# A change to a kernel

A Trainium2 kernel in raw Bass. Each change is traced through the code before it is run; then its result is given, and at the end why.

## The inputs

From the reference program:

~~~python
kernel_name = 'mk_xattn_ffn_d1_seqx_r2_3bbf11'
~~~

The reference program's inputs, by name, type and shape:

~~~text
x: float32 [8, 512, 512]
ctx_1024: float32 [8, 512, 512]
mask_BxS2_bf1: bool [8, 512]
L0_xattn_Wq: float32 [512, 512]
L0_xattn_bq: float32 [512]
L0_xattn_Wk: float32 [512, 512]
L0_xattn_bk: float32 [512]
L0_xattn_Wv: float32 [512, 512]
L0_xattn_bv: float32 [512]
L0_xattn_Wo: float32 [512, 512]
L0_xattn_bo: float32 [512]
L0_ffn_Ws: float32 [512, 8]
L0_ffn_bs: float32 [8]
L0_ffn_W1: float32 [8, 512, 2048]
L0_ffn_b1: float32 [8, 2048]
L0_ffn_W2: float32 [8, 2048, 512]
L0_ffn_b2: float32 [8, 512]
~~~

## The kernel

This version passes the check below. Parts that the changes do not touch are left out, as marked.

~~~python
import itertools
from contextlib import ExitStack
import concourse.bass as bass
from concourse import mybir
F32 = mybir.dt.float32
F32R = mybir.dt.float32r
BF16 = mybir.dt.bfloat16
F16 = mybir.dt.float16
I32 = mybir.dt.int32
U8 = mybir.dt.uint8
ALU = mybir.AluOpType
ACT = mybir.ActivationFunctionType
AX = mybir.AxisListType
P = 128
QUAD = 32
BANK = 512
MASKED = 2.0 ** 100
B, S, D = 8, 512, 512
H, DH = 16, 32
E, F = 8, 2048
N = B * S
K = N // E
DC = D // P
TB = S // P
KT = S // P
NT = N // P
HG = P // DH
GB = H // HG
NG = B * GB
NGEN = 8
NX = 4
NST = 3
NP_ = 10
PAIR = 2
NPAIR = KT // PAIR
NSTAT = 4
NSCORE = NG * KT * HG
AHEAD = 6
ROW_MASK, ROWS_MAX, ROWS_ALL = 3 * DH, 3 * DH + 1, 3 * DH + 3
SCALE = float(DH) ** -0.5
EPS = 1e-5
def raw(ap):
    return ap.bitcast(F32)
class Waiter:
    def __init__(self, engine):
        self.engine = engine
        self.passed = {}
    def wait_ge(self, sem, value):
        if self.passed.get(id(sem), 0) < value:
            self.engine.wait_ge(sem, value)
            self.passed[id(sem)] = value
class Part:
    def __init__(self, engine, step, at, cost, after, line, takes, frees):
        self.engine, self.step, self.at = engine, step, at
        self.busy, self.seen, self.moving = cost if len(cost) == 3 else (*cost, 0.0)
        self.after, self.line = after, line
        self.takes, self.frees = takes, frees
        self.ready = None
class Plan:
    def __init__(self, agenda):
        self.agenda = agenda
        self.parts = {}
        self.lines = {}
    def add(self, engine, step, at, after=(), line=None, takes=None, frees=None, cost=None):
        line = (engine, line or step[0])
        part = Part(engine, step, at + LAG.get(line, 0), cost or COST[engine][step[0]], after, line, takes, frees)
        self.parts[(engine,) + step] = part
        self.lines.setdefault(line, []).append(part)
    def run(self):
# ... lines 70 to 79 left out
        def startable(part):
# ... lines 81 to 88 left out
            if part.takes:
# ... lines 90 to 93 left out
                if kind in HELD:
                    n = taken[kind] - HELD[kind]
                    if n >= len(returned[kind]):
                        return None
                    if n >= 0:
# ... lines 99 to 104 left out
        moved = 0.0
        left = len(self.parts)
        while left:
            best = None
            for engine in a.order:
                able = []
                for line in lines_of[engine]:
                    if head[line] < len(self.lines[line]):
                        part = self.lines[line][head[line]]
                        start = startable(part)
# ... lines 115 to 161 left out
    def add(self, *step):
        self.steps.append(step)
# ... lines 164 to 176 left out
    def give_bank(self, key, i):
        self.bank[key] = (i, self.bank_uses[i], self.bank_fills[i])
        self.bank_uses[i] += 1
        if key[0] != "att":
            self.bank_fills[i] += 1
    def take_bank(self, key):
        i = next(k for k in self.bank_order if k not in self.bank_open)
        self.bank_order.remove(i)
        self.bank_order.append(i)
        if i in self.bank_late:
            self.flush()
        self.give_bank(key, i)
        return i
    def put_late(self, key, step):
        self.bank_late[self.bank[key][0]] = step
        self.later.append(step)
    def take_slot(self, key):
        i = self.slot_turn % NX
        self.slot_turn += 1
        self.slot[key] = i
        self.slot_before[key] = self.slot_holder[i]
        self.slot_holder[i] = key
        self.slot_loads[i] += 1
        self.load_no[key] = self.slot_loads[i]
        if key[0] == "residual":
            self.residuals[i] += 1
            self.residual_no[key[1:]] = self.residuals[i]
    def take_ln(self, key):
        self.ln_turn[key] = self.ln_turns
        self.ln_turns += 1
    def load(self, kind, b, t):
        self.add("first", kind, t)
        self.slot["load", kind, b, t] = t
    def stats(self, b, t):
        self.take_ln(("x", b, t))
        self.add("stats", b, t)
    def project(self, w, g, i):
        key = ("proj", w, g)
        if i == 0:
            self.bank_open.add(self.take_bank(key))
        self.add("proj", w, g, i)
        if i == DC - 1:
            bank = self.bank[key][0]
            self.bank_open.discard(bank)
            self.bank_order.remove(bank)
            self.bank_order.append(bank)
            self.put_late(key, ("proj_lo", w, g))
    def with_bank(self, *step):
        self.take_bank(step)
        self.add(*step)
    def max_of(self, g, h, t):
        key = ("max", g, h, t)
        self.with_bank(*key)
        self.put_late(key, ("sum", g, h, t))
    def max_rows(self, g):
        self.with_bank("rows", g)
        self.put_late(("rows", g), ("rows_lo", g))
# ... lines 234 to 313 left out
ENGINES = ("pe", "act", "dve", "pool", "sync")
COST = {
# ... lines 316 to 333 left out
UNDER_WAY, POOL_WAKE = 0.63, 0.52
STATISTICS = (1.020, 1.10)
LOOK = 0.03531
HELD = {"max": 3, "score": 2}
LAG = {
# ... lines 339 to 346 left out
K_AT = ((-0.90864, 0.55258), (0.61054, 0.66684), (0.32282, 0.60109), (-0.16392, -0.06662))
Q_AT = ((0.57995, 0.61005), (0.66339, 1.0318), (0.59153, 0.6359), (-0.0893, 0.59079))
MAX_AT = ((-0.55297, 0.64095), (0.29419, 0.38826), (-0.12355, 0.53628), (-0.0328, 0.05514))
ROWS_AT, RECIP_AT, RDEN_AT, OSPLIT_AT, ATT_AT = -10.45384, 13.14954, 1.23202, -19.1984, 0.75786
SPAN = {
# ... lines 352 to 356 left out
def spread(span, k, n):
    return span[0] + (span[1] - span[0]) * (k + 0.5) / n
# ... lines 359 to 362 left out
    def tile_at(kind, b, t):
        group, *span = SPAN[kind]
        return GB * b + group + spread(span, t, TB)
# ... lines 366 to 372 left out
    def slot_done(key):
        was, *at = a.slot_before[key]
        if was == "wo":
            return [("act", "wsplit", "o", at[0]), ("dve", "wsplit", "o", at[0])]
        if was == "load" and at[0] == "c":
            return [("act", "csplit", *at[1:]), ("dve", "csplit_lo", *at[1:])]
        if was == "load":
            return [("pe", "turn", *at[1:])]
        if was == "residual":
            return [("pe", "route", *at), ("sync", "x1_norm", *at)]
        return []
# ... lines 384 to 390 left out
    def ln_done(key):
        n = lns.index(key) - NSTAT
        if n < 0:
            return []
        was, *at = lns[n]
        return [("dve", "norm" if was == "x" else "x1_norm", *at)]
# ... lines 397 to 402 left out
        i, before = g - 2, (g - 2) % GB
# ... lines 404 to 458 left out
            def at(kind):
                return tile_at(kind, b, t)
# ... lines 461 to 475 left out
            def at(kind):
                return tile_at(kind, b, t)
# ... lines 478 to 517 left out
def attention_moe_kernel(nc, x, ctx_T, mask, Wq, bq, Wk, bk, Wv, bv, Wo, bo,
                         Ws, bs, W1, b1_T, W2, b2, out, hn_rows, mask_rows, qk_rows):
    ROW = hn_rows.shape[1]
    assert x.shape == (B, S, D) and ctx_T.shape == (B, D, S) and W1.shape == (E, D, F)
    x_tok = x.rearrange("b s d -> (b s) d")
    out_tok = out.rearrange("b s d -> (b s) d")
    W_IN = {"q": Wq, "k": Wk, "v": Wv}
    agenda = attention_agenda()
    with ExitStack() as top:
        def sem(name):
            return top.enter_context(nc.semaphore(name))
        def sb(scope, name, shape, dt=F32):
            return scope.enter_context(nc.sbuf_tensor(name, shape, dt))
        ps_gen = [top.enter_context(nc.psum_tensor(f"ps_gen{i}", [P, BANK], F32)) for i in range(NGEN)]
# ... lines 532 to 576 left out
        FB = 2 * P
        NPIECE = F // FB
        NF = F // P
        TT = K // P
        PIECES = E * NPIECE
        NR = 3
        A_N, B_N = QUAD, K // QUAD
        TOK0 = N // 2
        FIRST, REST = (0, 1), tuple(range(2, E))
        BITS = {FIRST: 3, REST: 2}
        SHIFTS = {g: list(range(30 - BITS[g], -1, -BITS[g])) for g in (FIRST, REST)}
# ... lines 588 to 596 left out
        after = sb(p3, "after", [P, P], BF16)
        tok = sb(p3, "tok", [P, NT], F16)
        dig_a = sb(p3, "dig_a", [P, A_N], F16)
        dig_b = sb(p3, "dig_b", [P, B_N], F16)
        count_of = sb(p3, "count_of", [P, 8], I32)
        shift_of = {g: sb(p3, f"shift_of{len(g)}", [P, len(SHIFTS[g])], I32) for g in (FIRST, REST)}
        sb(p3, "pad4", [P, 96])
        offsets = {g: sb(p3, f"offsets{len(g)}", [P, len(SHIFTS[g]), 1 << BITS[g]], I32) for g in (FIRST, REST)}
        hT = [[sb(p3, f"hT_{k}{i}", [P, DC, K], F32R) for k in ("hi", "lo")] for i in range(2)]
        gel = [sb(p3, f"gel{i}", [P, K]) for i in range(2)]
# ... lines 607 to 623 left out
        low_i = sb(p3, "low_i", [P, E, NT], I32)
        high_i = sb(p3, "high_i", [P, E, NT], I32)
        low_h = sb(p3, "low_h", [P, E, NT], F16)
        high_h = sb(p3, "high_h", [P, E, NT], F16)
        hot_a = sb(p3, "hot_a", [P, NT * 2 * A_N], F16)
        hot_b = sb(p3, "hot_b", [P, NT * 2 * B_N], F16)
        gelu_seen = sb(p3, "gelu_seen", [P, 1])
        p3.close()
# ... lines 632 to 668 left out
        s_probs_store = sem("s_probs_store")
        s_tables, s_offsets, s_sel = sem("s_tables"), sem("s_offsets"), sem("s_sel")
        s_asked, s_counted = sem("s_asked"), sem("s_counted")
        s_marked, s_totalled, s_totals, s_ranked = sem("s_marked"), sem("s_totalled"), sem("s_totals"), sem("s_ranked")
        s_hot, s_listed, s_idx = sem("s_hot"), sem("s_listed"), sem("s_idx")
        s_w1_in = [sem(f"s_w1_in{i}") for i in range(NR)]
        s_w2_in = [sem(f"s_w2_in{i}") for i in range(NR)]
# ... lines 676 to 684 left out
        def ps(*key):
            return ps_gen[agenda.bank[key][0]]
        def full(*key):
            i, _, fill = agenda.bank[key]
            return s_full[i], fill + 1
        def drained(*key):
            i, use, _ = agenda.bank[key]
            return s_drained[i], use + 1
        def free(*key):
            i, use, _ = agenda.bank[key]
            return s_drained[i], use
        def full_sem(*key):
            return s_full[agenda.bank[key][0]]
        def drained_sem(*key):
            return s_drained[agenda.bank[key][0]]
        W_NO = {"k": 0, "q": 4, "v": 8, "o": 12}
        def tile_in(kind, b, t):
            slot = agenda.slot["load", kind, b, t]
            return v_sb[:, slot, :] if (kind, b) == ("c", 0) else x_in[slot][:, :]
        def tile_landed(kind, b, t):
            if b == 0:
                return s_first_in[kind][t], 16
            key = ("load", kind, b, t)
            return s_x_in[agenda.slot[key]], 16 * agenda.load_no[key]
        def residual_slot(b, t):
            return agenda.slot["residual", b, t]
        def hn_tile(b, t):
            if b == B - 1 and t < TB - 2:
                return p_ring[t][:, :]
            if (b, t) == (B - 1, TB - 2):
                return bo_b[:, :]
            if (b, t) == (B - 1, TB - 1):
                return hnT[:, :, :].rearrange("p c t -> p (c t)")
            return x_in[residual_slot(b, t)][:, :]
        def normalised(b, t):
            return drained("out", b, t) if b == B - 1 else (s_norm_x1, b * TB + t + 1)
        def stage_of(w, c):
            if w == "o":
                return x_in[agenda.slot["wo", c]]
            return p_ring[(W_NO[w] + c) % NP_]
        def staged(w, c):
            if w == "o":
                return s_x_in[agenda.slot["wo", c]], 16 * agenda.load_no["wo", c]
            n = W_NO[w] + c
            return s_w_in[n % NP_], 16 * (n // NP_ + 1)
        def stat_slot(key):
            return agenda.ln_turn[key] % NSTAT
        def mask_rows_put(g):
            return len({i // GB for i in range(g % NST, g + 1, NST)})
        def hnT_of(n):
            return hnT if n < NT - TB else v_sb[:, n - (NT - TB), :].rearrange("p (c t) -> p c t", c=DC)
        def wide_rt(t):
            return t[:, :].rearrange("p (t a) -> p t a", a=1).to_broadcast([P, TB, E])
        PICKS = 7
        PICK_ROWS = {"k": ((0, 1), (2,)), "q": ((0, 2), (1,))}
        picks = qst[2][:, :, :].rearrange("p a (h r d) -> p a h r d", r=HG, d=DH)
        def pick(w, part, h):
            return qst[2][:, 2 * "kq".index(w) + part, h * P:(h + 1) * P]
        def picked_all():
            return full("pick", "q", HG - 1)
        def stacked(g):
            return g // NST + (1 if g % NST else 0)
        def stack_of(w, g):
            return (qst if w == "q" else kst)[g % NST]
        def bias_of(w, g):
            b, c4 = divmod(g, GB)
            return bias_q[:, b, c4:c4 + 1] if w == "q" else bias_cols[:, DC + c4:DC + c4 + 1]
        def kept(w, g, part):
            return qk_rows["qk".index(w), g % 2, part]
        def kept_rows(w, g, part):
            return kept(w, g, part).rearrange("(h d) s -> d h s", d=DH)
        x1_stored = [(s_x1_store[i], 16 * agenda.residuals[i]) for i in range(NX)]
        hn_stored = [(s_hn_store[i], 16 * agenda.residuals[i]) for i in range(NX)] + [(s_probs_store, 16 * B)]
        projections_done = [full("proj", "q", NG - 1), full("proj", "k", NG - 1), full("v", B - 1, TB - 1)]
        def round_at(i):
            return i - 2 if 2 <= i < 2 + len(SHIFTS[REST]) else None
        MARK_AT = 2 + len(SHIFTS[REST])
        HOT_AT = {0: (1,), MARK_AT + 3: (2, 3), MARK_AT + 7: (4, 5), MARK_AT + 11: (6, 7)}
        def rounds_before(group):
            return 0 if group == FIRST else len(SHIFTS[FIRST])
        def pairs_of(group):
            return [(e0, e0 + 1) for e0 in group[::2]]
        def listed_before(exps):
            return {0: 0, 1: 1, 2: 2, 4: 3, 6: 4}[exps[0]]
        EARLY = 2
        def w1_landed(n):
            return s_w1_in[n % NR], 16 * (n // NR + 1)
        def w2_landed(n):
            return s_w2_in[n % NR], 16 * (n // NR + 1)
        def w1_split(n):
            return (s_split_early, 2 * n + 1) if n < EARLY else (s_split, 4 * (n - EARLY) + 2)
        def w2_split(n):
            return (s_split_early, 2 * n + 2) if n < EARLY else (s_split, 4 * (n - EARLY) + 4)
        order = [(ex, j) for ex in range(E) for j in range(NF)]
        TAIL = 4
        BODY = len(order) - TAIL
        def gel_of(m):
            return gel_tail[m - BODY - 2] if m >= BODY + 2 else gel_s[m % 2]
        def three(psum, pairs, e):
            n = len(pairs)
            for i, ((wh, wl), (mh, ml)) in enumerate(pairs):
                e.matmul(psum, lhsT=wh, rhs=mh, start=(i == 0), stop=False)
                e.matmul(psum, lhsT=wh, rhs=ml, start=False, stop=False)
                last = e.matmul(psum, lhsT=wl, rhs=mh, start=False, stop=(i == n - 1))
            return last
        def sync_program(e):
            on = Waiter(e)
            def load_piece(n):
                ex, j = divmod(n, NPIECE)
                r = n % NR
                if n >= NR:
                    on.wait_ge(*w2_split(n - NR))
                e.dma_start(w1_raw[r][:, :, :], W1[ex, :, j * FB:(j + 1) * FB].rearrange("(c p) f -> p c f", p=P)
                            ).then_inc(s_w1_in[r], 16)
                e.dma_start(w2_raw[r][:, :, :], W2[ex, j * FB:(j + 1) * FB, :].rearrange("(c p) d -> p c d", p=P)
                            ).then_inc(s_w2_in[r], 16)
            def load_b2(ex):
                k = ex % 2
                if ex >= 2:
                    on.wait_ge(s_yb, TT * (ex - 1))
                e.dma_start(b2_b[k][:, :], b2[ex:ex + 1, :].to_broadcast([P, D])).then_inc(s_b2[k], 16)
            for kind, *at in agenda.order["sync"]:
                if kind == "first":
# ... lines 808 to 810 left out
                elif kind == "small":
                    e.dma_start(ws_sb[:, :, 0:E], Ws.rearrange("(c p) n -> p c n", p=P)).then_inc(s_small_in, 16)
                    e.dma_start(bs_b[:, :], bs.rearrange("(a n) -> a n", a=1).to_broadcast([P, E])).then_inc(s_small_in, 16)
                    e.dma_start(bo_b[:, :], bo.rearrange("(a n) -> a n", a=1).to_broadcast([P, D])).then_inc(s_small_in, 16)
                elif kind == "bias_in":
                    for n, v in enumerate((bq, bk, bv)):
# ... lines 817 to 841 left out
                elif kind == "mask_row":
# ... lines 843 to 846 left out
                    if g >= NST:
                        on.wait_ge(*full("score", g - NST, KT - 1, HG - 1))
                    src = raw(mask_rows[b:b + 1, :]).rearrange("p (a n) -> p a n", a=1).to_broadcast([1, HG, S])
                    e.dma_start(raw(kst[k][ROW_MASK:ROW_MASK + 1, :, :]), src).then_inc(s_mask_row[k], 16)
                elif kind == "rows_out":
# ... lines 852 to 912 left out
        def gpsimd_program(e):
            on = Waiter(e)
            def rsqrt(key):
                turn, i = agenda.ln_turn[key], stat_slot(key)
                on.wait_ge(s_ident, 3)
                on.wait_ge(s_ln, 3 * turn + 3)
                e.tensor_tensor(rstd[i][:, :], rstd[i][:, :], half[:, :], ALU.pow).then_inc(s_rstd, 1)
# ... lines 920 to 939 left out
            for kind, *at in agenda.order["pool"]:
# ... lines 941 to 990 left out
                elif kind == "recip":
# ... lines 992 to 996 left out
                    e.tensor_copy(rden_wide[:, :, :].rearrange("p t (h d) -> p t h d", d=DH),
                                  rden[:, :].rearrange("p (h t d) -> p t h d", t=TB, d=1).to_broadcast([P, TB, HG, DH])
                                  ).then_inc(s_rden_wide, 1)
                elif kind == "add_bias":
                    b, t = at
                    xs = residual_slot(b, t)
                    on.wait_ge(s_small_in, 16 * 3)
                    on.wait_ge(s_x_in[xs], 16 * agenda.load_no["residual", b, t])
                    e.tensor_tensor(x_in[xs][:, :], x_in[xs][:, :], bo_b[:, :], ALU.add).then_inc(s_x1, 1)
                elif kind == "out":
                    rsqrt(("x1", *at))
                elif kind == "tables":
                    for s, value in projections_done:
                        on.wait_ge(s, value)
                    n = 0
                    def made(instruction):
                        nonlocal n
                        n += 1
                        instruction.then_inc(s_tables, 1)
                        on.wait_ge(s_tables, n)
                    made(e.iota(count_of[:, :], pattern=[[1, 8]], base=0, channel_multiplier=0))
                    for group in (FIRST, REST):
                        made(e.iota(shift_of[group][:, :], pattern=[[-BITS[group], len(SHIFTS[group])]], base=SHIFTS[group][0],
                                    channel_multiplier=0))
                    made(e.iota(tok[:, :], pattern=[[P, NT]], base=-TOK0, channel_multiplier=1, allow_small_or_imprecise_dtypes=True))
                    made(e.iota(dig_a[:, :], pattern=[[1, A_N]], base=0, channel_multiplier=0, allow_small_or_imprecise_dtypes=True))
                    made(e.iota(dig_b[:, :], pattern=[[1, B_N]], base=0, channel_multiplier=0, allow_small_or_imprecise_dtypes=True))
                    made(e.memset(ones_h[:, :], 1.0))
                    made(e.affine_select(out=tri[:, :], in_=ones_h[:, :], compare_op=ALU.is_ge, fill=0.0,
                                         base=0, pattern=[[1, P]], channel_multiplier=-1))
                    made(e.memset(after[:, :], 0.0))
                    for n4 in range(4):
                        c = slice(n4 * NT, (n4 + 1) * NT)
                        made(e.affine_select(out=after[c, c], in_=ones_h[c, c], compare_op=ALU.is_gt, fill=0.0,
                                             base=0, pattern=[[1, NT]], channel_multiplier=-1))
                    for n2 in range(2):
                        made(e.memset(after[2 * n2 * NT:(2 * n2 + 1) * NT, (2 * n2 + 1) * NT:(2 * n2 + 2) * NT], 1.0))
                    assert n == TABLES
            def gather(ex):
                for tt in range(TT):
                    slot = (ex % 2) * TT + tt
                    if ex >= 2:
                        on.wait_ge(s_y, TT * (ex - 2) + tt + 1)
                    on.wait_ge(s_idx, TT * (ex + 1))
                    for s, value in hn_stored:
                        on.wait_ge(s, value)
                    e.indirect_dma_start(rows[slot][:, :], None, hn_rows[:, :],
                                         bass.IndirectOffsetOnAxis(ap=idx[:, ex, tt:tt + 1], axis=0)).then_inc(s_rows[slot], 16)
            gather(0)
            gather(1)
            for s, value in x1_stored:
                on.wait_ge(s, value)
            for ex in range(E):
                for tt in range(TT):
                    if ex < E - 1:
                        on.wait_ge(s_y, TT * ex + tt + 1)
                    else:
                        on.wait_ge(s_yb, TT * ex + tt + 1)
                    for other in range(TT):
                        if ex > 0:
                            on.wait_ge(s_add[other], 16 * ex)
                    where = bass.IndirectOffsetOnAxis(ap=idx[:, ex, tt:tt + 1], axis=0)
                    if ex < E - 1:
                        e.indirect_dma_start(out_tok, where, y_out[tt][:, :], None, compute_op=ALU.add).then_inc(s_add[tt], 16)
                    else:
                        e.indirect_dma_start(out_tok, where, y_out[tt][:, :], None).then_inc(s_add[tt], 16)
                if ex + 2 < E:
                    gather(ex + 2)
                if ex == E - 2:
                    for tt in range(TT):
                        on.wait_ge(s_idx, TT * E)
                        on.wait_ge(s_y, TT * (E - 1))
                        for other in range(TT):
                            on.wait_ge(s_add[other], 16 * (E - 1))
                        e.indirect_dma_start(y_sb[tt][:, :], None, out_tok,
                                             bass.IndirectOffsetOnAxis(ap=idx[:, E - 1, tt:tt + 1], axis=0)).then_inc(s_sum_in[tt], 16)
            for tt in range(TT):
                on.wait_ge(s_add[tt], 16 * E)
        def scalar_program(e):
# ... lines 1076 to 1175 left out
            def rows_hi(ex, tt):
                r = ex * TT + tt
                on.wait_ge(s_tr, r + 1)
                if ex >= 2:
                    on.wait_ge(s_up, NF * (ex - 1))
                e.activation(hT[ex % 2][0][:, :, tt * P:(tt + 1) * P], ps_tr[r % 2 if ex == 0 else 0][:, :].rearrange("p (c t) -> p c t", c=DC),
                             ACT.Copy).then_inc(s_hT_hi, 1)
            def gelu(m):
                k = m % 2
                bias = b1_cols[:, m:m + 1]
                on.wait_ge(s_b1_in, 16)
                on.wait_ge(s_up, m + 1)
                if m >= BODY + 2:
                    on.wait_ge(s_gel_lo, m - 1)
                elif m >= 2:
                    on.wait_ge(s_down, m - 1)
                e.activation(gel[k][:, :], ps_up[k][:, :], ACT.Gelu_apprx_tanh, bias=bias).then_inc(s_gelu, 1)
                e.activation(gel_of(m)[0][:, :], ps_up[k][:, :], ACT.Gelu_apprx_tanh, bias=bias).then_inc(s_gelu, 1)
# ... lines 1194 to 1196 left out
            for i, (ex, j) in enumerate(order):
                if i + 1 < len(order):
                    gelu(i + 1)
                if i == BODY - TT - 1:
# ... lines 1201 to 1214 left out
        def vector_program(e):
            on = Waiter(e)
            def statistics(key, src):
                turn, i = agenda.ln_turn[key], stat_slot(key)
                e.bn_stats(stat[i][:, :], src).then_inc(s_ln, 1)
                on.wait_ge(s_ln, 3 * turn + 1)
                e.bn_aggr(mv[i][:, :], stat[i][:, :]).then_inc(s_ln, 1)
                on.wait_ge(s_ln, 3 * turn + 2)
                e.tensor_scalar(rstd[i][:, :], mv[i][:, 1:2], EPS, None, ALU.add).then_inc(s_ln, 1)
            def normalise(key, tile, done, dst=None):
                turn, i = agenda.ln_turn[key], stat_slot(key)
                on.wait_ge(s_rstd, turn + 1)
                e.tensor_scalar(tile if dst is None else dst, tile, mv[i][:, 0:1], rstd[i][:, 0:1], ALU.subtract, ALU.mult).then_inc(done, 1)
            for kind, *at in agenda.order["dve"]:
                if kind == "stats":
# ... lines 1230 to 1235 left out
                elif kind == "turn_lo":
# ... lines 1237 to 1241 left out
                    e.scalar_tensor_tensor(lo[:, :, cols], ps("turn", b, t)[:, :].rearrange("p (c t) -> p c t", c=DC), keep[:, b:b + 1],
                                           raw(hi[:, :, cols]), ALU.mult, ALU.subtract).then_inc(drained_sem("turn", b, t), 1)
                elif kind == "csplit_lo":
                    b, c = at
                    on.wait_ge(s_c_hi, b * DC + c + 1)
                    e.tensor_tensor(cT[1][:, c, :], tile_in("c", b, c), raw(cT[0][:, c, :]), ALU.subtract).then_inc(s_c_lo, 1)
                elif kind == "tables":
                    on.wait_ge(s_tables, TABLES)
                    for group in (FIRST, REST):
                        n, width = len(SHIFTS[group]), 1 << BITS[group]
                        e.tensor_tensor(offsets[group][:, :, :],
                                        count_of[:, 0:width].rearrange("p (k j) -> p k j", k=1).to_broadcast([P, n, width]),
                                        shift_of[group][:, :].rearrange("p (k j) -> p k j", j=1).to_broadcast([P, n, width]),
                                        ALU.logical_shift_left).then_inc(s_offsets, 1)
                elif kind == "mask":
# ... lines 1257 to 1259 left out
                    on.wait_ge(s_any, 2)
                    e.tensor_scalar(mask_any[:, 1:2], mask_any[:, 0:1], -MASKED, None, ALU.mult).then_inc(s_any, 1)
                    on.wait_ge(s_ident, 2)
                    e.tensor_scalar(mask_diag, ident[0:B, 0:B], mask_any[:, 0:1], None, ALU.mult).then_inc(s_any, 1)
                    on.wait_ge(s_any, 3)
                    e.tensor_scalar(mask_neg, mask_u8, 1.0, mask_any[:, 1:2], ALU.subtract, ALU.mult).then_inc(s_mask, 1)
                elif kind == "scale":
                    on.wait_ge(*full("scale"))
                    e.tensor_copy(keep[:, :], ps("scale")[:, 0:B]).then_inc(drained_sem("scale"), 1)
                elif kind == "bias":
                    on.wait_ge(*full("bias"))
                    e.tensor_copy(bias_cols[:, DC:3 * DC], ps("bias")[:, DC:3 * DC])
                    e.tensor_scalar(bias_cols[:, 0:DC], ps("bias")[:, 0:DC], -SCALE, None, ALU.mult).then_inc(drained_sem("bias"), 1)
                    on.wait_ge(*drained("bias"))
                    on.wait_ge(*drained("scale"))
                    e.tensor_tensor(bias_q[:, :, :], bias_cols[:, 0:DC].rearrange("p (b c) -> p b c", b=1).to_broadcast([P, B, DC]),
                                    keep[:, :].rearrange("p (b c) -> p b c", c=1).to_broadcast([P, B, DC]), ALU.mult).then_inc(s_any, 1)
                elif kind == "wsplit":
                    w, c = at
# ... lines 1279 to 1282 left out
                    e.scalar_tensor_tensor(w_lo[w][:, c, :], stage_of(w, c)[:, :], -SCALE if w == "q" else 1.0, raw(w_hi[w][:, c, :]),
                                           ALU.mult, ALU.subtract).then_inc(s_w_lo, 1)
                elif kind == "proj_lo":
                    w, g = at
# ... lines 1287 to 1307 left out
                elif kind == "rows_lo":
# ... lines 1309 to 1312 left out
                    e.scalar_tensor_tensor(max_rows[1], ps("rows", g)[0:HG * TB, 0:P], -1.0, raw(max_rows[0]),
                                           ALU.mult, ALU.subtract).then_inc(drained_sem("rows", g), 1)
                elif kind == "recip":
                    g, = at
# ... lines 1317 to 1328 left out
                elif kind == "divide":
# ... lines 1330 to 1332 left out
                    on.wait_ge(*drained("rden", g))
                    e.tensor_tensor(att_n[:, :], ps("att", g)[:, :], att_n[:, :], ALU.mult).then_inc(drained_sem("att", g), 1)
                elif kind == "v":
                    b, t = at
# ... lines 1337 to 1402 left out
                elif kind == "choice":
# ... lines 1404 to 1409 left out
                    on.wait_ge(s_lg, 9 * b + 8)
                    e.tensor_tensor(v, v, wide_rt(rt_sum), ALU.mult).then_inc(s_lg, 1)
            n_sel = 0
            def mark():
                nonlocal n_sel
                n_sel += 1
                return s_sel, 1
            def start_search():
                e.memset(thr[:, :], 0).then_inc(*mark())
            def ask(group, k):
                ne, nc_ = len(group), 1 << BITS[group]
                if k == 0:
                    e.memset(cnt[:, :], float(K)).then_inc(*mark())
                cand_v = cand[:, 0:ne * nc_].rearrange("p (e j) -> p e j", j=nc_)
                ind_v = ind[:, 0:NT * ne * (nc_ - 1)].rearrange("p (t e j) -> p t e j", e=ne, j=nc_ - 1)
                on.wait_ge(s_offsets, 2)
                on.wait_ge(s_sel, n_sel)
                e.tensor_tensor(cand_v, offsets[group][:, k:k + 1, :].to_broadcast([P, ne, nc_]),
                                thr[:, group[0]:group[0] + ne].rearrange("p (e a) -> p e a", a=1).to_broadcast([P, ne, nc_]),
                                ALU.bitwise_or).then_inc(*mark())
                on.wait_ge(s_sel, n_sel)
                e.tensor_tensor(ind_v, probs[:, :, group[0]:group[0] + ne].rearrange("p t (e a) -> p t e a", a=1)
                                .to_broadcast([P, NT, ne, nc_ - 1]),
                                cand_v.bitcast(F32)[:, :, 1:nc_].rearrange("p (a e) j -> p a e j", a=1)
                                .to_broadcast([P, NT, ne, nc_ - 1]), ALU.is_ge).then_inc(*(mark() if group == REST else (s_asked, 1)))
                if group == REST:
                    n = ne * (nc_ - 1)
                    on.wait_ge(s_sel, n_sel)
                    e.tensor_tensor(ind[:, 0:NT // 2 * n], ind[:, 0:NT // 2 * n], ind[:, NT // 2 * n:NT * n], ALU.add).then_inc(*mark())
                    on.wait_ge(s_sel, n_sel)
                    e.tensor_tensor(ind[:, 0:NT // 4 * n], ind[:, 0:NT // 4 * n], ind[:, NT // 4 * n:NT // 2 * n], ALU.add).then_inc(s_asked, 1)
            def answer(group, k):
                ne, nc_ = len(group), 1 << BITS[group]
                cand_v = cand[:, 0:ne * nc_].rearrange("p (e j) -> p e j", j=nc_)
                cnt_v = cnt[:, 0:ne * nc_].rearrange("p (e j) -> p e j", j=nc_)
                okc_v = okc[:, 0:ne * nc_].rearrange("p (e j) -> p e j", j=nc_)
                part = ps_den[:, 0:NT // 4 * ne * (nc_ - 1)].rearrange("p (t e j) -> p e j t", e=ne, j=nc_ - 1)
                on.wait_ge(s_counted, rounds_before(group) + k + 1)
                e.reduce_sum(cnt_v[:, :, 1:nc_], part, AX.X).then_inc(*mark())
                on.wait_ge(s_sel, n_sel)
                e.scalar_tensor_tensor(okc_v, cnt_v, float(K), cand_v.bitcast(F32), ALU.is_ge, ALU.mult).then_inc(*mark())
                on.wait_ge(s_sel, n_sel)
                e.reduce_max(thr[:, group[0]:group[0] + ne].bitcast(F32), okc_v, AX.X).then_inc(*mark())
            def mark_chosen(group):
                ne, e0 = len(group), group[0]
                wide_thr = thr[:, e0:e0 + ne].bitcast(F32).rearrange("p (e a) -> p e a", a=1).to_broadcast([P, ne, NT])
                mine = probs[:, :, e0:e0 + ne].rearrange("p t e -> p e t")
                on.wait_ge(s_sel, n_sel)
                e.tensor_tensor(marks[:, e0:e0 + ne, 0, :], mine, wide_thr, ALU.is_gt).then_inc(*mark())
                e.tensor_tensor(marks[:, e0:e0 + ne, 1, :], mine, wide_thr, ALU.is_equal).then_inc(s_marked, 1)
            def keep_totals(group):
                n = len(pairs_of(group)) * P
                on.wait_ge(s_totalled, 1 if group == FIRST else 2)
                e.tensor_copy(totals[:, 0:n], ps_first[:, 0:n] if group == FIRST else ps_den[:, 0:n]).then_inc(s_totals, 1)
            def slots(group):
                ne, e0 = len(group), group[0]
                c = slice(e0, e0 + ne)
                rank = ps_den[:, 0:ne * 2 * NT].rearrange("p (e m t) -> p e m t", m=2, t=NT)
                on.wait_ge(s_ranked, 1 if group == FIRST else 2)
                e.tensor_tensor(ranked[:, 0:ne, :, :], rank, marks[:, c, :, :], ALU.mult).then_inc(*mark())
                on.wait_ge(s_sel, n_sel)
                e.scalar_tensor_tensor(slot_i[:, c, :], ranked[:, 0:ne, 0, :], -1.0, ranked[:, 0:ne, 1, :], ALU.add, ALU.add).then_inc(*mark())
                on.wait_ge(s_sel, n_sel)
                e.tensor_single_scalar(low_i[:, c, :], slot_i[:, c, :], A_N - 1, ALU.bitwise_and).then_inc(*mark())
                t_low = n_sel
                e.tensor_single_scalar(high_i[:, c, :], slot_i[:, c, :], 5, ALU.arith_shift_right).then_inc(*mark())
                t_high = n_sel
                on.wait_ge(s_sel, t_low)
                e.tensor_copy(low_h[:, c, :], low_i[:, c, :]).then_inc(*mark())
                on.wait_ge(s_sel, t_high)
                e.tensor_copy(high_h[:, c, :], high_i[:, c, :]).then_inc(*mark())
            def hot_view(tile, ne, width):
                return tile[:, 0:NT * ne * width].rearrange("p (t e a) -> p t e a", e=ne, a=width)
            def hot_low(exps):
                ne, e0 = len(exps), exps[0]
                on.wait_ge(s_listed, listed_before(exps))
                on.wait_ge(s_sel, n_sel)
                e.tensor_tensor(hot_view(hot_a, ne, A_N),
                                low_h[:, e0:e0 + ne, :].rearrange("p e (t a) -> p t e a", a=1).to_broadcast([P, NT, ne, A_N]),
                                dig_a[:, :].rearrange("p (t e a) -> p t e a", t=1, e=1).to_broadcast([P, NT, ne, A_N]),
                                ALU.is_equal).then_inc(*mark())
            def hot_high(exps):
                ne, e0 = len(exps), exps[0]
                on.wait_ge(s_listed, listed_before(exps))
                e.tensor_tensor(hot_view(hot_b, ne, B_N),
                                high_h[:, e0:e0 + ne, :].rearrange("p e (t a) -> p t e a", a=1).to_broadcast([P, NT, ne, B_N]),
                                dig_b[:, :].rearrange("p (t e a) -> p t e a", t=1, e=1).to_broadcast([P, NT, ne, B_N]),
                                ALU.is_equal).then_inc(*mark())
                on.wait_ge(s_sel, n_sel)
                e.tensor_tensor(hot_view(hot_b, ne, B_N), hot_view(hot_b, ne, B_N),
                                tok[:, :].rearrange("p (t e a) -> p t e a", e=1, a=1).to_broadcast([P, NT, ne, B_N]),
                                ALU.mult).then_inc(s_hot, 1)
            def write_idx(exps):
                on.wait_ge(s_listed, listed_before(exps) + 1)
                for n, ex in enumerate(exps):
                    for r in range(P // QUAD):
                        src = ps_den[n * A_N:(n + 1) * A_N, n * B_N + r:(n + 1) * B_N:P // QUAD]
                        e.tensor_scalar(idx[r * QUAD:(r + 1) * QUAD, ex, :], src, float(TOK0), None, ALU.add).then_inc(s_idx, 1)
            def route_beside(i):
                if round_at(i - 1) is not None:
                    answer(REST, round_at(i - 1))
                if round_at(i) is not None:
                    ask(REST, round_at(i))
                if i == MARK_AT:
                    mark_chosen(REST)
                if i == MARK_AT + 1:
                    keep_totals(REST)
                if i == MARK_AT + 2:
                    slots(REST)
                if i in HOT_AT:
                    hot_low(HOT_AT[i])
                    if i == 0:
                        hot_high(HOT_AT[i])
                if i > 0 and i - 1 in HOT_AT and i > 1:
                    hot_high(HOT_AT[i - 1])
                if i == 1:
                    write_idx(HOT_AT[0])
                if i > 2 and i - 2 in HOT_AT:
                    write_idx(HOT_AT[i - 2])
            start_search()
            for k in range(len(SHIFTS[FIRST])):
                ask(FIRST, k)
                answer(FIRST, k)
            mark_chosen(FIRST)
            keep_totals(FIRST)
            slots(FIRST)
            hot_low((0,))
            hot_high((0,))
            write_idx((0,))
            def rows_lo(ex, tt):
                r = ex * TT + tt
                cols = slice(tt * P, (tt + 1) * P)
                on.wait_ge(s_hT_hi, r + 1)
                if ex >= 2:
                    on.wait_ge(s_up, NF * (ex - 1))
                hi, lo = hT[ex % 2]
                e.tensor_tensor(lo[:, :, cols], ps_tr[r % 2 if ex == 0 else 0][:, :].rearrange("p (c t) -> p c t", c=DC),
                                raw(hi[:, :, cols]), ALU.subtract).then_inc(s_hT_lo, 1)
            def gelu_lo(m):
                k = m % 2
                on.wait_ge(s_gelu, 2 * m + 2)
                hi, lo = gel_of(m)
                e.tensor_tensor(lo[:, :], gel[k][:, :], raw(hi[:, :]), ALU.subtract).then_inc(s_gel_lo, 1)
            def split_piece(n):
                r = n % NR
                on.wait_ge(*w1_landed(n))
                if n >= NR:
                    on.wait_ge(s_up, 2 * (n - NR) + 2)
                e.tensor_copy(w1s[r][0][:, :, :], w1_raw[r][:, :, :]).then_inc(s_split, 1)
                on.wait_ge(s_split, 4 * (n - EARLY) + 1)
                e.tensor_tensor(w1s[r][1][:, :, :], w1_raw[r][:, :, :], raw(w1s[r][0][:, :, :]), ALU.subtract).then_inc(s_split, 1)
                on.wait_ge(*w2_landed(n))
                if n >= NR:
                    on.wait_ge(s_down, 2 * (n - NR) + 2)
                e.tensor_copy(w2s[r][0][:, :, :], w2_raw[r][:, :, :]).then_inc(s_split, 1)
                on.wait_ge(s_split, 4 * (n - EARLY) + 3)
                e.tensor_tensor(w2s[r][1][:, :, :], w2_raw[r][:, :, :], raw(w2s[r][0][:, :, :]), ALU.subtract).then_inc(s_split, 1)
            def early_w1_lo(n):
                on.wait_ge(s_split_act, 2 * n + 1)
                e.tensor_tensor(w1s[n][1][:, :, :], w1_raw[n][:, :, :], raw(w1s[n][0][:, :, :]), ALU.subtract).then_inc(s_split_early, 1)
            def early_w2_lo(n):
                on.wait_ge(s_split_act, 2 * n + 2)
                e.tensor_tensor(w2s[n][1][:, :, :], w2_raw[n][:, :, :], raw(w2s[n][0][:, :, :]), ALU.subtract).then_inc(s_split_early, 1)
            rows_lo(0, 0)
            rows_lo(0, 1)
# ... lines 1575 to 1581 left out
            for i, (ex, j) in enumerate(order):
                if i + 1 < len(order):
                    gelu_lo(i + 1)
                if i == len(order) - 1:
                    for tt in range(TT):
                        slot = (ex % 2) * TT + tt
# ... lines 1588 to 1590 left out
                        e.scalar_tensor_tensor(y_out[tt][:, :], ps_y[tt], rows[slot][:, D + ex:D + ex + 1], b2_scaled[tt][:, :],
                                               ALU.mult, ALU.add).then_inc(s_yb, 1)
                elif j == NF - 1:
                    on.wait_ge(s_b2[ex % 2], 16 * (ex // 2 + 1))
# ... lines 1595 to 1612 left out
        def tensor_program(e):
# ... lines 1614 to 1749 left out
                    on.wait_ge(*drained("route", b, t))
                    on.wait_ge(s_small_in, 16 * 3)
                    on.wait_ge(s_ws0, 1)
                    for c in range(DC):
                        last = e.matmul(ps("logits", b, t)[c * QUAD:(c + 1) * QUAD, 0:P], lhsT=ws_sb[:, c, :], rhs=own[:, c, :],
                                        start=True, stop=True)
                    last.then_inc(full_sem("logits", b, t), 1)
                elif kind == "back":
                    b, t = at
                    on.wait_ge(*free("back", b, t))
                    on.wait_ge(*drained("logits", b, t))
                    e.transpose(ps("back", b, t)[:, 0:P], hnT_of(b * TB + t)[:, 0, :], ident[:, :]).then_inc(full_sem("back", b, t), 1)
            def count(group, k):
                ne, nc_ = len(group), 1 << BITS[group]
                part = NT // 4 * ne * (nc_ - 1)
                for i in range(NGEN):
                    on.wait_ge(s_drained[i], agenda.bank_uses[i])
                on.wait_ge(s_tables, TABLES)
                on.wait_ge(s_asked, rounds_before(group) + k + 1)
                parts = 1 if group == REST else 4
                for n in range(parts):
                    last = e.matmul(ps_den[:, 0:part], lhsT=ones_h[:, :], rhs=ind[:, n * part:(n + 1) * part], start=(n == 0), stop=(n == parts - 1))
                last.then_inc(s_counted, 1)
            def keep_busy(n, psum=ps_gen[2]):
                on.wait_ge(s_drained[2], agenda.bank_uses[2])
                on.wait_ge(s_split_act, 1)
                for _ in range(n):
                    e.matmul(psum[:, :], lhsT=w1s[0][0][:, 0, 0:P], rhs=w1s[0][0][:, 0:2, :], start=True, stop=True)
            def pair_marks(e0):
                return marks[:, e0:e0 + 2, :, :].rearrange("p e m t -> p (e m t)")
            def total(group):
                psum = ps_first if group == FIRST else ps_den
                on.wait_ge(s_marked, 1 if group == FIRST else 2)
                for n, (e0, _) in enumerate(pairs_of(group)):
                    last = e.matmul(psum[:, n * P:(n + 1) * P], lhsT=pair_marks(e0), rhs=ones_h[:, :], start=True, stop=True)
                last.then_inc(s_totalled, 1)
            def rank_all(group):
                on.wait_ge(s_totals, 1 if group == FIRST else 2)
                for n, (e0, _) in enumerate(pairs_of(group)):
                    c = slice(n * P, (n + 1) * P)
                    e.matmul(ps_den[:, c], lhsT=tri[:, :], rhs=pair_marks(e0), start=True, stop=False)
                    last = e.matmul(ps_den[:, c], lhsT=totals[:, c], rhs=after[:, :], start=False, stop=True)
                last.then_inc(s_ranked, 1)
            def list_slots(exps):
                ne = len(exps)
                a = hot_a[:, 0:NT * ne * A_N].rearrange("p (t m) -> p t m", t=NT)
                b = hot_b[:, 0:NT * ne * B_N].rearrange("p (t m) -> p t m", t=NT)
                on.wait_ge(s_hot, listed_before(exps) + 1)
                if exps == (1,):
                    on.wait_ge(s_hT_lo, TT)
                for t in range(NT):
                    last = e.matmul(ps_den[0:ne * A_N, 0:ne * B_N], lhsT=a[:, t, :], rhs=b[:, t, :], start=(t == 0), stop=(t == NT - 1))
                last.then_inc(s_listed, 1)
            def route_beside(i):
                if round_at(i - 1) is not None:
                    count(REST, round_at(i - 1))
                if i == MARK_AT + 1:
                    total(REST)
                if i == MARK_AT + 2:
                    rank_all(REST)
                if i == 1:
                    list_slots(HOT_AT[0])
                if i > 2 and i - 2 in HOT_AT:
                    list_slots(HOT_AT[i - 2])
            for k in range(len(SHIFTS[FIRST])):
                count(FIRST, k)
                if k > 1:
                    keep_busy(4)
            total(FIRST)
            rank_all(FIRST)
            keep_busy(12)
            list_slots((0,))
            keep_busy(12)
            def turn_rows(ex, tt):
                r = ex * TT + tt
                slot = (ex % 2) * TT + tt
                on.wait_ge(s_idx, TT)
                if ex > 0:
                    on.wait_ge(s_hT_lo, r)
                elif r >= 2:
                    on.wait_ge(s_hT_lo, r - 1)
                on.wait_ge(s_rows[slot], 16 * (ex // 2 + 1))
                for c in range(DC):
                    last = e.transpose(ps_tr[r % 2 if ex == 0 else 0][:, c * P:(c + 1) * P], rows[slot][:, c * P:(c + 1) * P], ident[:, :])
                last.then_inc(s_tr, 1)
            def up(m):
                ex, j = divmod(m, NF)
                n = m // 2
                w = w1s[n % NR]
                col = slice((j % 2) * P, (j % 2 + 1) * P)
                hh = hT[ex % 2]
                if m >= 2:
                    on.wait_ge(s_gelu, 2 * (m - 1))
                on.wait_ge(*w1_split(n))
                on.wait_ge(s_hT_lo, TT * (ex + 1))
                three(ps_up[m % 2][:, :], [((w[0][:, c, col], w[1][:, c, col]), (hh[0][:, c, :], hh[1][:, c, :]))
                                           for c in range(DC)], e).then_inc(s_up, 1)
# ... lines 1847 to 1859 left out
            def down(m):
                ex, j = divmod(m, NF)
                for tt in range(TT):
                    last = down_tile(m, tt)
                    if j == NF - 1 and tt < TT - 1:
                        last.then_inc(s_y_full, 1)
                last.then_inc(s_down, 1)
            def up_half(m, n2, high):
                w = w1s[0]
                col = slice(m * P, (m + 1) * P)
                toks = slice(n2 * (K // 2), (n2 + 1) * (K // 2))
                psum = ps_up[m][:, toks]
                if high:
                    on.wait_ge(s_hT_hi, 2 * n2 + 2)
                    on.wait_ge(s_split_act, 1)
# ... lines 1875 to 1898 left out
            for i, (ex, j) in enumerate(order[:BODY]):
# ... lines 1900 to 1903 left out
                if ex + 1 < E and NF - 6 <= j < NF - 2:
                    turn_rows(ex + 1, j - (NF - 6))
            for m in range(BODY + 1, len(order)):
                up(m)
            for tt in range(TT):
                for m in range(BODY, len(order)):
                    last = down_tile(m, tt)
                last.then_inc(s_tail, 1)
        TABLES = 15
        with nc.Block() as block:
            @block.sync
            def _(e):
                sync_program(e)
            @block.gpsimd
            def _(e):
                gpsimd_program(e)
            @block.scalar
            def _(e):
                scalar_program(e)
            @block.vector
            def _(e):
                vector_program(e)
            @block.tensor
            def _(e):
                tensor_program(e)
_INS = ['x', 'ctx_1024', 'mask_BxS2_bf1', 'L0_xattn_Wq', 'L0_xattn_bq', 'L0_xattn_Wk', 'L0_xattn_bk', 'L0_xattn_Wv',
        'L0_xattn_bv', 'L0_xattn_Wo', 'L0_xattn_bo', 'L0_ffn_Ws', 'L0_ffn_bs', 'L0_ffn_W1', 'L0_ffn_b1', 'L0_ffn_W2',
        'L0_ffn_b2']
def kernel(**inputs):
# ... lines 1933 to 1937 left out
    for name in _INS:
# ... lines 1939 to 1944 left out
        args.append(nc.dram_tensor(f"in_{name}", a.shape, mybir.dt.from_np(a.dtype), kind="ExternalInput").ap())
    b, s, d = inputs['x'].shape
    e = inputs['L0_ffn_Ws'].shape[1]
    out = nc.dram_tensor("out_x", (b, s, d), F32, kind="ExternalOutput").ap()
    hn_rows = nc.dram_tensor("hn_rows", (b * s, d + e), F32, kind="Internal").ap()
    mask_rows = nc.dram_tensor("mask_rows", inputs['mask_BxS2_bf1'].shape, F32R, kind="Internal").ap()
    qk_rows = nc.dram_tensor("qk_rows", (2, 2, 2, 128, s), F32, kind="Internal").ap()
# ... lines 1952 to 1955 left out
~~~

## The check

Each version is built for the chip and then run in the instruction-level simulator with its race detector on. The run must end, and the outputs must be finite and agree with the reference within bounds. A version can fail by a data race, a semaphore race, a deadlock, NaN or inf, wrong values, a read of memory that it has not written, or a refusal by the build. The simulator fills memory that was never written with NaN and refuses most reads of bytes that still belong to an earlier tile.

## Change 1, to the kernel above

~~~diff
--- before.py
+++ after.py
@@ -767,6 +767,7 @@
         def listed_before(exps):
             return {0: 0, 1: 1, 2: 2, 4: 3, 6: 4}[exps[0]]
         EARLY = 2
+        HIGH_AT = 2 + 4 * len(SHIFTS[FIRST]) + 8
         def w1_landed(n):
             return s_w1_in[n % NR], 16 * (n // NR + 1)
         def w2_landed(n):
@@ -1032,6 +1033,13 @@
                     for n2 in range(2):
                         made(e.memset(after[2 * n2 * NT:(2 * n2 + 1) * NT, (2 * n2 + 1) * NT:(2 * n2 + 2) * NT], 1.0))
                     assert n == TABLES
+            def number_first():
+                high = hot_b[:, 0:NT * B_N].rearrange("p (t a) -> p t a", a=B_N)
+                on.wait_ge(s_sel, HIGH_AT)
+                on.wait_ge(s_tables, TABLES)
+                e.tensor_tensor(high, high, tok[:, :].rearrange("p (t a) -> p t a", a=1).to_broadcast([P, NT, B_N]), ALU.mult
+                                ).then_inc(s_hot, 1)
+            number_first()
             def gather(ex):
                 for tt in range(TT):
                     slot = (ex % 2) * TT + tt
@@ -1474,10 +1482,10 @@
                 t_low = n_sel
                 e.tensor_single_scalar(high_i[:, c, :], slot_i[:, c, :], 5, ALU.arith_shift_right).then_inc(*mark())
                 t_high = n_sel
+                on.wait_ge(s_sel, t_high)
+                e.tensor_copy(high_h[:, c, :], high_i[:, c, :]).then_inc(*mark())
                 on.wait_ge(s_sel, t_low)
                 e.tensor_copy(low_h[:, c, :], low_i[:, c, :]).then_inc(*mark())
-                on.wait_ge(s_sel, t_high)
-                e.tensor_copy(high_h[:, c, :], high_i[:, c, :]).then_inc(*mark())
             def hot_view(tile, ne, width):
                 return tile[:, 0:NT * ne * width].rearrange("p (t e a) -> p t e a", e=ne, a=width)
             def hot_low(exps):
@@ -1487,14 +1495,18 @@
                 e.tensor_tensor(hot_view(hot_a, ne, A_N),
                                 low_h[:, e0:e0 + ne, :].rearrange("p e (t a) -> p t e a", a=1).to_broadcast([P, NT, ne, A_N]),
                                 dig_a[:, :].rearrange("p (t e a) -> p t e a", t=1, e=1).to_broadcast([P, NT, ne, A_N]),
-                                ALU.is_equal).then_inc(*mark())
+                                ALU.is_equal).then_inc(*(mark() if exps != (0,) else (s_totals, 1)))
             def hot_high(exps):
                 ne, e0 = len(exps), exps[0]
                 on.wait_ge(s_listed, listed_before(exps))
+                on.wait_ge(s_sel, n_sel)
                 e.tensor_tensor(hot_view(hot_b, ne, B_N),
                                 high_h[:, e0:e0 + ne, :].rearrange("p e (t a) -> p t e a", a=1).to_broadcast([P, NT, ne, B_N]),
                                 dig_b[:, :].rearrange("p (t e a) -> p t e a", t=1, e=1).to_broadcast([P, NT, ne, B_N]),
                                 ALU.is_equal).then_inc(*mark())
+                if exps == (0,):
+                    assert n_sel == HIGH_AT, n_sel
+                    return
                 on.wait_ge(s_sel, n_sel)
                 e.tensor_tensor(hot_view(hot_b, ne, B_N), hot_view(hot_b, ne, B_N),
                                 tok[:, :].rearrange("p (t e a) -> p t e a", e=1, a=1).to_broadcast([P, NT, ne, B_N]),
@@ -1533,8 +1545,8 @@
             mark_chosen(FIRST)
             keep_totals(FIRST)
             slots(FIRST)
+            hot_high((0,))
             hot_low((0,))
-            hot_high((0,))
             write_idx((0,))
             def rows_lo(ex, tt):
                 r = ex * TT + tt
@@ -1784,7 +1796,7 @@
                     last = e.matmul(psum[:, n * P:(n + 1) * P], lhsT=pair_marks(e0), rhs=ones_h[:, :], start=True, stop=True)
                 last.then_inc(s_totalled, 1)
             def rank_all(group):
-                on.wait_ge(s_totals, 1 if group == FIRST else 2)
+                on.wait_ge(s_totals, 1 if group == FIRST else 3)
                 for n, (e0, _) in enumerate(pairs_of(group)):
                     c = slice(n * P, (n + 1) * P)
                     e.matmul(ps_den[:, c], lhsT=tri[:, :], rhs=pair_marks(e0), start=True, stop=False)
@@ -1795,6 +1807,8 @@
                 a = hot_a[:, 0:NT * ne * A_N].rearrange("p (t m) -> p t m", t=NT)
                 b = hot_b[:, 0:NT * ne * B_N].rearrange("p (t m) -> p t m", t=NT)
                 on.wait_ge(s_hot, listed_before(exps) + 1)
+                if exps == (0,):
+                    on.wait_ge(s_totals, 1)
                 if exps == (1,):
                     on.wait_ge(s_hT_lo, TT)
                 for t in range(NT):
~~~

### Trace

1. The diff, hunk by hunk.
 - `HIGH_AT = 2 + 4 * len(SHIFTS[FIRST]) + 8` is a new constant for a value of `s_sel`.
 - `number_first()` is new on GpSimd, before `gather(0)`. It waits on `s_sel` and `s_tables`, multiplies `hot_b` by `tok` in place and increments `s_hot`.
 - `slots` swaps the copies to `high_h` and `low_h`.
 - `hot_low` increments `s_totals` instead of `s_sel` for `(0,)`.
 - `hot_high` gains a wait on `s_sel`, and returns before the multiply for `(0,)`.
 - The first search calls `hot_high((0,))` and then `hot_low((0,))`.
 - `rank_all` waits for `s_totals` 3 instead of 2 for REST.
 - `list_slots` waits for `s_totals` 1 when `exps == (0,)`.

2. Does `HIGH_AT` match the marks? `SHIFTS[FIRST]` is `range(27, -1, -3)`, 10 values, so `HIGH_AT` is 2 + 40 + 8 = 50. By hand: `start_search` gives 1 and the `cnt` memset at k = 0 gives 2. Each FIRST round marks once in `ask` (the indicator goes to `s_asked`) and three times in `answer`: 6 after k = 0, 22 after k = 4, 42 after k = 9. `mark_chosen(FIRST)` marks once (43), and its second write goes to `s_marked`. `slots` marks six times (49). `hot_high((0,))` marks once: 50. The build-time assert holds.

3. Is the swap in `slots` covered? `t_low` is 46 and `t_high` is 47. The `high_h` copy waits for 47, after `high_i`. The `low_h` copy waits for 46, which has passed already. `hot_high((0,))` then waits for 49, so both copies are complete. `hot_low((0,))` waits for 50. Both reads are closed by `on.wait_ge(s_sel, n_sel)`.

4. Is the GpSimd multiply legal and fed? `hot_b` and `tok` are F16 tiles in SBUF. K = 4096 / 8 = 512, so B_N = 16 and NT = 32. The view `hot_b[:, 0:512]` as `[P, 32, 16]` is the region that `hot_view(hot_b, 1, B_N)` writes. The wait for 50 covers the DVE comparison, and the wait for 15 on `s_tables` covers `tok`, made by this same engine. The multiply is partition by partition and touches no PSUM.

5. Could the added wait on Pool form a cycle? `number_first` follows the whole pool agenda, so `tables` has been issued. DVE reaches 50 through `s_offsets`, `s_counted`, `s_totalled` and `s_ranked`. The PE steps behind those need `s_tables`, `s_asked`, `s_marked`, `s_totals` ≥ 1, the `s_drained` counts and, for `keep_busy(4)`, `s_split_act`, and none needs a gather. The `s_totals` value 1 comes from `keep_totals(FIRST)`. GpSimd then produces `s_hot` 1, PE produces `s_listed` 1, and `write_idx((0,))` feeds the gathers. No cycle appears.

6. Can `s_hot` be met by the wrong increment, now that two engines raise it? `list_slots((0,))` waits for 1. The first DVE increment of `s_hot` comes in `hot_high((1,))`, after `on.wait_ge(s_listed, 1)`, which only `list_slots((0,))` raises. The Pool increment is therefore always first, and the same chain orders the rewriting of `hot_b` after Pool's multiply and PE's read.

7. What values does `s_totals` take? All its printed increments are on DVE: `keep_totals(FIRST)` brings it to 1, `hot_low((0,))` to 2, `keep_totals(REST)` to 3. `rank_all(REST)` waits for 3, which requires the REST totals. That renumbering is consistent. `rank_all(FIRST)` waits for 1, which is `keep_totals(FIRST)`.

8. What orders the PE read of `hot_a` in `list_slots((0,))` after the DVE write in `hot_low((0,))`? Formerly `hot_low` marked `s_sel`, `hot_high` followed, its multiply waited for `n_sel`, and `s_hot` carried that to PE. Now `hot_low` announces itself only as `s_totals` 2. The new wait reads `on.wait_ge(s_totals, 1)`. Value 1 was reached by `keep_totals(FIRST)`, long before; `rank_all(FIRST)` on PE has already waited for it. This wait therefore adds nothing.

9. Does another path close it? The `s_hot` wait for 1 leads to Pool's multiply, then to `s_sel` 50, which is `hot_high((0,))`. `hot_low((0,))` is issued after `hot_high` on DVE, itself waiting for 50, so it starts at about the same moment as Pool's multiply. Pool does not wait for it. `keep_busy(12)` waits on `s_drained[2]` and `s_split_act`, neither raised by this instruction; it is only elapsed time. The remaining printed order between them, `s_ranked`, lies before `hot_low`. `hot_a[:, 0:1024]` is thus written by DVE and read as `lhsT` by PE with no order.

10. How would it appear? DVE writes 1024 elements per partition while Pool handles 512 with two inputs. The Trainium skill's GPSIMD reference puts such an op near 2.6 cycles per element, so both take roughly a microsecond and the finish order is a matter of timing. Engines synchronise only through semaphores, as the skill's architecture overview states, so the detector can flag the pair whichever finishes first. Stale or NaN contents of `hot_a` would be a consequence of the same gap.

11. Are the later experts affected? For `(1,)` and the pairs, `hot_low` still marks `s_sel`, and the multiply in `hot_high` waits for `n_sel` before raising `s_hot`. The next write of `hot_a`, in `hot_low((1,))`, waits for `s_listed` 1, which PE raises after its read. Those are ordered.

12. Weighing. The counts, the Pool operand and the shared `s_hot` hold. The unordered pair on `hot_a` exists on every schedule: the awaited value is one too low for the increment it is meant to observe. No deadlock or refusal comes before it in the printed lines. The forecast is a data race between `hot_low((0,))` on DVE and the first matmuls of `list_slots((0,))` on PE.

Verdict before the run: it fails with a data race (chance of passing: 3 in 100).

### Result

The version failed with a data race.

~~~text
RaceCondition: Single-core race (core 0)
READ(hot_a) without proper synchronization with prior op WRITE(hot_a) which is DVE instruction #1370, but this READ is only synchronized with DVE instructions through #1369.
Prior Instruction I-8675 : DVE TensorTensor wait:S[s_sel]>=50 out=[dt.float16@hot_a_set:[[2048, 128], [1, 1024]]] in=[dt.float16@low_h_set:[[256, 128], [1, 32], [0, 32]], dt.float16@dig_a_set:[[32, 128], [0, 32], [1, 32]]] op=AluOpType.is_equal  update:S[s_totals]++1
Current Instruction I-15552 :  PE Matmult wait:S[s_hot]>=1 out=[dt.float32@ps_gen6_set:[[512, 32], [1, 16]]] in=[dt.float16@hot_b_set:[[1024, 128], [1, 16]], dt.float16@hot_a_set:[[2048, 128], [1, 32]]] start_tensor_calc=True stop_tensor_calc=False tile_size=(128, 32) tile_position=(0, 0) 
~~~

## Trying a fix

Steps 8 and 9 found it: DVE #1370, `hot_low((0,))`, raises `s_totals` to 2, while PE's read of `hot_a`, I-15552, is synchronised only through #1369. `list_slots((0,))` waits for 1, reached in `keep_totals(FIRST)`. The repair must await 2; the REST threshold of 3 already counts this increment.

~~~diff
--- before.py
+++ after.py
@@ -1809,5 +1809,5 @@
                 on.wait_ge(s_hot, listed_before(exps) + 1)
                 if exps == (0,):
-                    on.wait_ge(s_totals, 1)
+                    on.wait_ge(s_totals, 2)
                 if exps == (1,):
                     on.wait_ge(s_hT_lo, TT)
~~~

`s_totals` reaches 2 only when `hot_low((0,))` completes, so every matmul of `list_slots((0,))` reads a finished `hot_a`. `hot_low((0,))` needs `s_sel` 50 and nothing from that listing, so no cycle arises. The third increment, in `keep_totals(REST)`, follows `s_totalled` 2, which PE raises after this wait, so it cannot satisfy it early. The remaining risk is a second fault in lines left out or a race that the first stop concealed. Chance of passing: 94 in 100.

The patched version passed the check.

The run confirms the larger wait in the simulator; the patched version was not run on a chip. The patch cures the fault and keeps every part of the change. "The repair must await 2" is too strong: `hot_low((0,))` could mark `s_sel` again, with `list_slots((0,))` waiting for `s_sel` 51 and the REST threshold of `s_totals` back at 2. The forecast's order of `keep_totals(REST)` after this listing leans on `route_beside` calls that are left out.

## Why change 1 failed

Engines synchronise only through semaphores, as the Trainium skill's architecture overview states, and a wait for a value that an earlier increment reached orders nothing after it. Before the change, the DVE multiply waited for both comparisons before it raised `s_hot`, so one wait covered both operands. On a chip PE could read `hot_a` before it is complete and list wrong slots; `keep_busy(12)` only spends time. How often this would happen is not run.

The trace in hindsight. The forecast was right. Step 8 decided it, and step 9 ruled out the path through Pool's multiply; both hold. The recount for step 2 gives 10 rounds, 42 after k = 9, 46 and 47 for `t_low` and `t_high`, and 50 at `hot_high((0,))`. Step 10's closeness in time is an estimate, not run. The patched version keeps `HIGH_AT`, the Pool multiply, the swapped copies and the `s_totals` count of 3 for REST, so its pass supports steps 2 to 7 in the simulator.

To carry over. When a completion signal is moved to a semaphore that already counts other events, recount every earlier increment and check that the awaited value cannot be reached without the new one, or that another path orders the pair. When one of two operands' producers moves to another engine, check that the consumer's waits still cover both.
